# A change to a kernel

A Trainium2 kernel in raw Bass. Each change is traced through the code before it is run; then its result is given, and at the end why.

## The inputs

The reference program's inputs, by name, type and shape:

~~~text
x: float32 [32, 64, 1024]
cond_128: float32 [32, 128]
L0_cond_W0: float32 [128, 128]
L0_cond_b0: float32 [128]
L0_cond_W1: float32 [128, 128]
L0_cond_b1: float32 [128]
L0_cond_W2: float32 [128, 8]
L0_cond_b2: float32 [8]
L0_cond_weight: float32 [8, 64, 64, 1]
L0_cond_bias_k: float32 [8, 64]
L0_ffn_W_base: float32 [1024, 1024]
L0_ffn_gate_W: float32 [8, 1024]
L0_ffn_A: float32 [8, 8, 1024]
L0_ffn_B: float32 [8, 1024, 8]
~~~

## The kernel

This version passes the check below. Parts that the changes do not touch are left out, as marked.

~~~python
import concourse.bass as bass
from concourse import mybir
from contextlib import ExitStack
F32 = mybir.dt.float32
F32R = mybir.dt.float32r
U32 = mybir.dt.uint32
I32 = mybir.dt.int32
ACT = mybir.ActivationFunctionType
ALU = mybir.AluOpType
AX = mybir.AxisListType
P = 128
BATCH, CH, D = 32, 64, 1024
TOK = BATCH * CH
TILES = TOK // P
PAIRS = TILES // 2
KC = D // P
K = 8
E, R = 8, 8
ER = E * R
SCALING = 2.0
HID = 128
GZ = E + ER
OG = P // K // 2
# ... lines 24 to 35 stand in the diff
NCOL = GZ + D
assert sum(WIDTH) == NCOL
SKIP = [GZ, 0, 0]
OUT0 = [0, WIDTH[0] - GZ, WIDTH[0] - GZ + WIDTH[1]]
OUTN = [WIDTH[0] - GZ, WIDTH[1], WIDTH[2]]
# ... lines 41 to 47 left out
PIECES = G * KC // PC
PER_G = KC // PC
WARM = 10
def build(nc, x, xt, wext, wn, bt, small, out):
    x_t = x.rearrange("b c h -> (b c) h").rearrange("(t p) h -> t p h", p=P)
    out_t = out.rearrange("b c h -> (b c) h").rearrange("(t p) h -> t p h", p=P)
    with ExitStack() as ctx:
        def sb(name, shape, dt=F32):
            return ctx.enter_context(nc.sbuf_tensor(name, shape, dt))
        def ps(name):
            return ctx.enter_context(nc.psum_tensor(name, [P, 512], F32))
        def sem(name):
            return ctx.enter_context(nc.semaphore(name))
        def over(name, shape, at, dt=F32):
            return nc.alloc_sbuf_tensor_at(name, shape, dt, offset=at)
# ... lines 63 to 67 left out
        u2 = over("u2", [P, WB], raw_at + 8192)
        u3 = over("u3", [P, WB], raw_at + 9664)
        lora2 = over("lora2", [P, 2, ER], raw_at + 11136)
        late_at = raw_at + 4 * KC * WIDTH[0]
        s_raw = [over(f"s_raw{n}", [P, D // 2], late_at + 2048 * n) for n in range(2)]
        c22 = over("c22", [P, WB], late_at + 4096)
        S_AT = {1: 5568, 2: 19328, 3: 9664, 4: 15232}
        s_hi = {n: over(f"s{n}_hi", [P, D // 2], late_at + at, F32R) for n, at in S_AT.items()}
        s_lo = {n: over(f"s{n}_lo", [P, D // 2], late_at + at + 2048, F32R) for n, at in S_AT.items()}
        zl_hi = over("zl_hi", [P, WB], late_at + S_AT[1], F32R)
        zl_lo = over("zl_lo", [P, WB], late_at + S_AT[1] + 1472, F32R)
        small_at = late_at + 13760
        zg = over("zg", [P, 2, GZ], small_at)
        top2 = over("top2", [P, 2, 8], small_at + 576)
        top2_at = over("top2_at", [P, 2, 8], small_at + 640, U32)
        onehot2 = over("onehot2", [P, 2, 2, E], small_at + 704)
        gate_w = over("gate_w", [P, 2, 2, E], small_at + 960)
        gate2 = over("gate2", [P, 2, E], small_at + 1216)
        ratio2 = over("ratio2", [P, 2, 1], small_at + 1280)
        denom2 = over("denom2", [P, 2, 1], small_at + 1312)
        weight2 = over("weight2", [P, 2, 2], small_at + 1344)
        w_hi = sb("w_hi", [P, KC * NCOL], F32R)
# ... lines 90 to 102 stand in the diff
        par = sb("par", [P, C_ALL])
        b_hi = over("b_hi", [P, D], par_at, F32R)
        b_lo = sb("b_lo", [P, D], F32R)
        xt_raw = sb("xt_raw", [P, 2, D])
        xt_hi = sb("xt_hi", [P, 2, D], F32R)
        xt_lo = sb("xt_lo", [P, 2, D], F32R)
        z_hi = sb("z_hi", [P, NCOL], F32R)
        z_lo = sb("z_lo", [P, NCOL], F32R)
        out_sb = sb("out_sb", [P, 2, D])
# ... lines 112 to 118 stand in the diff
        ones_32 = sb("ones_32", [P, P])
        att_max = sb("att_max", [BATCH, 1])
        att_exp = sb("att_exp", [BATCH, K])
        att_sum = sb("att_sum", [BATCH, 1])
# ... lines 123 to 125 left out
        att_diag = sb("att_diag", [P, OG, TILES])
        ident32 = sb("ident32", [BATCH, BATCH])
        group_mask = sb("group_mask", [P, REP])
        ident = sb("ident", [P, P])
# ... lines 130 to 141 left out
        gate = sb("gate", [P, E])
        lora = sb("lora", [P, ER])
        lora_split = sb("lora_split", [P, 2, ER], F32R)
# ... lines 145 to 152 stand in the diff
        s_ps = ps("s_ps")
        mlp_loaded = sem("mlp_loaded")
        par_loaded = sem("par_loaded")
# ... lines 156 to 162 left out
        consts = sem("consts")
        ones_ready = sem("ones_ready")
        ones32_ready = sem("ones32_ready")
# ... lines 166 to 175 left out
        bias_ready = sem("bias_ready")
        agg_mm = sem("agg_mm")
        agg_ready = sem("agg_ready")
        w0_hi_ready = sem("w0_hi_ready")
# ... lines 180 to 186 stand in the diff
        bias_t_hi_ready = sem("bias_t_hi_ready")
        bias_t_lo_ready = sem("bias_t_lo_ready")
        row_zeroed = sem("row_zeroed")
# ... lines 190 to 209 left out
        tt_mm = sem("tt_mm")
        tt_copied = sem("tt_copied")
        bb_hi = sem("bb_hi")
# ... lines 213 to 225 stand in the diff
        x_lo_ready = sem("x_lo_ready")
        x0_hi_ready = sem("x0_hi_ready")
        x1_hi_ready = sem("x1_hi_ready")
# ... lines 229 to 239 left out
        main_done = sem("main_done")
# ... lines 241 to 243 left out
        agg_banks = [o_ps[1], o_ps[2], t_ps, z_ps[2]]
# ... lines 245 to 249 left out
        T_RAW = {1: 4, 2: 10, 3: 8, 4: 6}
# ... lines 251 to 257 left out
        def x_half(half):
            return slice(half * D // 2, (half + 1) * D // 2)
# ... lines 260 to 269 left out
        def _(sp):
            def load_xt(t, parity):
                sp.dma_start(xt_raw[:, parity, :], xt[t]).then_inc(xt_loaded[parity], 16)
            def load_xn(t, parity):
                sp.dma_start(x_nat[:, parity, :], x_t[t]).then_inc(xn_loaded[parity], 16)
            def load_x01(t, half):
                cols = x_half(half)
                sp.dma_start(xt_raw[:, t, cols], xt[t][:, cols]).then_inc((x0_loaded, x1_loaded)[t][half], 16)
            def load_w(n):
                sp.dma_start(piece(w_raw, n), piece(wext, n)).then_inc(w_loaded[n], 16)
# ... lines 280 to 282 left out
            sp.dma_start(par[:, 0:C_MLP], small[:, 0:C_MLP]).then_inc(mlp_loaded, 16)
# ... lines 284 to 288 left out
            sp.dma_start(par[:, C_MLP:C_ALL], small[:, C_MLP:C_ALL]).then_inc(par_loaded, 16)
            for n in range(PER_G, PIECES):
                load_w(n)
            for half in range(2):
                sp.dma_start(out_sb[half * ER:(half + 1) * ER, 0, :], bt).then_inc(bt_loaded, 16)
            sp.wait_ge(x01_lo_ready, 3)
            load_xt(2, 0)
            sp.wait_ge(w_lo_ready, PER_G)
            sp.wait_ge(g_part_ready, 1)
            load_xn(0, 0)
            load_xn(1, 1)
            def load_wn(n):
                sp.dma_start(w_nat[:, n % NAT, :], wn[n * P:(n + 1) * P, :]).then_inc(wn_loaded[n % NAT], 16)
            for n in range(NAT):
                load_wn(n)
            sp.wait_ge(x01_lo_ready, 4)
            load_xt(3, 1)
            for n in range(NAT, KC):
                sp.wait_ge(r_step, n - NAT + 1)
                load_wn(n)
            def load_rows(t):
                for row, src in ((ROW_HI, bias_t_hi), (ROW_HI + 1, bias_t_lo), (ROW_LO, bias_t_hi)):
                    sp.dma_start(lora_b[row:row + 1, t % 2, :].bitcast(F32),
                                 src[t:t + 1, :].bitcast(F32)).then_inc(row_loaded[t % 2], 16)
            def step(j, parity, keep=False):
                t = 2 * j + parity
                sp.wait_ge(evacuated, G * t)
                if not keep:
# ... lines 317 to 324 stand in the diff
            sp.wait_ge(x_lo_ready, 2)
            load_xt(5, 1)
            for t in range(2):
                sp.wait_ge(late_biased, t + 1)
                sp.dma_start(out_t[t], out_sb[:, t, :]).then_inc(out_stored[t], 16)
            step(1, 1)
            step(2, 0)
            def store(t, lo, hi):
                sp.dma_start(out_t[t][:, lo:hi], out_sb[:, t % 2, lo:hi]).then_inc(out_stored[t % 2], 16)
            for j in range(J0, PAIRS):
                q, e, f = j - J0, 2 * j, 2 * j + 1
                if j < PAIRS - 1:
                    sp.wait_ge(s_added, NS * q + 4)
                    load_xt(e + 2, 0)
                    sp.wait_ge(xx_lo, 2 * q + 1)
                    load_xt(f + 2, 1)
                    for t, at in ((e, 3), (f, 6)):
                        sp.wait_ge(emptied, NO * q + at)
                        store(t, 0, D)
# ... lines 344 to 346 left out
            sp.wait_ge(emptied, done + 2)
            store(e, 0, OUT0[2])
            sp.wait_ge(emptied, done + 4)
            store(f, 0, OUT0[2])
            sp.wait_ge(emptied, done + 5)
            store(f, OUT0[2], D)
            sp.wait_ge(emptied, done + 6)
            store(e, OUT0[2], D)
            sp.wait_ge(out_stored[0], (PAIRS + 1) * 16)
            sp.wait_ge(out_stored[1], (PAIRS + 1) * 16)
        @block.gpsimd
        def _(pool):
            nc.gpsimd.memset(ones[:, :], 1.0).then_inc(consts, 1)
            nc.gpsimd.memset(ones_r[:, :].bitcast(F32), 1.0).then_inc(ones_ready, 1)
            nc.gpsimd.memset(ident32[:, :], 0.0).then_inc(consts, 1)
            nc.gpsimd.memset(group_mask[:, :], 1.0).then_inc(consts, 1)
            nc.gpsimd.memset(ident[:, :], 0.0).then_inc(consts, 1)
            nc.gpsimd.memset(ones_32[:, :], 1.0).then_inc(ones32_ready, 1)
            nc.gpsimd.memset(blk_hi[:, :, :].bitcast(U32), 0).then_inc(zeros_ready, 1)
            nc.gpsimd.memset(blk_lo[:, :, :].bitcast(U32), 0).then_inc(zeros_ready, 1)
            pool.wait_ge(consts, 4)
            nc.gpsimd.affine_select(out=ident32[:, :], in_=ident32[:, :], compare_op=ALU.not_equal, fill=1.0,
                                    base=0, pattern=[[-1, BATCH]], channel_multiplier=1).then_inc(consts, 1)
            nc.gpsimd.affine_select(out=group_mask[:, :], in_=group_mask[:, :], compare_op=ALU.is_ge, fill=0.0,
                                    base=0, pattern=[[-K, REP]], channel_multiplier=1).then_inc(consts, 1)
            pool.wait_ge(consts, 6)
            nc.gpsimd.affine_select(out=group_mask[:, :], in_=group_mask[:, :], compare_op=ALU.is_ge, fill=0.0,
                                    base=K - 1, pattern=[[K, REP]], channel_multiplier=-1).then_inc(consts, 1)
            nc.gpsimd.affine_select(out=ident[:, :], in_=ident[:, :], compare_op=ALU.not_equal, fill=1.0,
                                    base=0, pattern=[[-1, P]], channel_multiplier=1).then_inc(consts, 1)
# ... lines 377 to 392 stand in the diff
                cols = x_half(half)
                act.wait_ge(x1_loaded[half], 16)
                nc.scalar.activation(xt_hi[:, 1, cols], xt_raw[:, 1, cols],
                                     ACT.Copy).then_inc((x1_hi_ready, x_hi_ready)[half], 1)
            def x_high(j, parity, first=False):
                t = 2 * j + parity
                act.wait_ge(xt_loaded[parity], j * 16)
                act.wait_ge(z_done, z_place(0, G - 1) if first else G * (t - 1))
                nc.scalar.activation(xt_hi[:, parity, :], xt_raw[:, parity, :], ACT.Copy).then_inc(x_hi_ready, 1)
            def w_high(n):
                act.wait_ge(w_loaded[n], 16)
                nc.scalar.activation(piece(w_hi, n), piece(w_raw, n), ACT.Copy).then_inc(w_hi_ready, 1)
            def z_high(t, g, first=False):
                act.wait_ge(z_done, z_place(t, g))
                if not first:
                    act.wait_ge(o_done, G * (t - 1) + g + 1)
                nc.scalar.activation(z_cols(z_hi, g), z_at(t, g)[:, 0:WIDTH[g]], ACT.Copy).then_inc(z_hi_ready, 1)
            def block_high(t, parity, first=False):
                if not first:
                    act.wait_ge(o_done, G * (t - 1))
                for s in range(2):
                    rows = slice(CH * s, CH * (s + 1))
                    nc.scalar.activation(blk_hi[rows, parity, rows],
                                         agg[rows, bass.ds(t, 1), :].rearrange("p t c -> p (t c)"),
                                         ACT.Copy).then_inc(blk_hi_ready, 1)
# ... lines 418 to 434 stand in the diff
                nc.scalar.activation(lora_b[0:ER, t % 2, :], t_ps[0:ER, 0:P], ACT.Copy).then_inc(lora_t_ready, 1)
            def t_high(n, h):
                dst, src = (t_hi[n][:, h * 2 * WB:(h + 1) * 2 * WB], T_RAW[n]) if n != 3 else (piece(w_hi, 8 + h), 8)
                nc.scalar.activation(dst, piece(w_raw, src + h), ACT.Copy).then_inc(t_hi_ready, 1)
            def step(j, parity, sums=False):
                t = 2 * j + parity
                z_high(t - 1, 2)
                lora_copy(t - 1)
# ... lines 443 to 450 stand in the diff
                    t_high(2, 0)
                    t_high(2, 1)
                z_high(t, 1)
                ratio_exp(t)
                if sums:
                    act.wait_ge(t_add, 2)
                    t_high(1, 0)
# ... lines 458 to 464 stand in the diff
                act.wait_ge(gate_step, GATE_STEPS * t + 3)
                nc.scalar.activation(ratio[:, 0:1], top[:, 0:1], ACT.Exp, bias=top[:, 1:2],
                                     scale=-1.0).then_inc(ratio_ready, 1)
            def gelu(layer, at):
                act.wait_ge(mlp_mm, layer + 1)
                nc.scalar.activation(act_g[:, layer, :], s_ps[:, BATCH * layer:BATCH * (layer + 1)], ACT.Gelu,
                                     bias=par[:, at:at + 1]).then_inc(mlp_g, 1)
# ... lines 472 to 480 left out
            nc.scalar.activation(att_exp[:, :], s_ps[0:BATCH, 64:64 + K], ACT.Exp, bias=att_max[:, 0:1],
                                 accum_out=att_sum[:, 0:1]).then_inc(att_exped, 1)
# ... lines 483 to 485 left out
            w_high(2 * PER_G)
            for g in range(NG // AGG_BANK):
                act.wait_ge(agg_mm, g + 1)
# ... lines 489 to 504 stand in the diff
            act.wait_ge(bt_loaded, 32)
            nc.scalar.activation(b_hi[:, :], out_sb[:, 0, :], ACT.Copy).then_inc(b_hi_ready, 1)
            z_high(0, 2, first=True)
            x_high(1, 0, first=True)
            z_high(1, 0)
            row_sum(0)
            lora_copy(0)
            block_high(1, 1, first=True)
            row_sum(1)
            z_high(1, 1)
            row_sum(2)
            row_sum(3)
            ratio_exp(1)
# ... lines 518 to 525 stand in the diff
            def ss_high(q, n):
                act.wait_ge(s_added, NS * q + n)
                nc.scalar.activation(s_hi[n][:, :], s_raw[n % 2 if n != 4 else 1][:, :], ACT.Copy).then_inc(s_hi_ready, 1)
            def xx_high(j, parity):
                act.wait_ge(xt_loaded[parity], j * 16)
                nc.scalar.activation(xt_hi[:, parity, :], xt_raw[:, parity, :], ACT.Copy).then_inc(xx_hi, 1)
            def bb_high(t, parity):
                for s in range(2):
                    rows = slice(CH * s, CH * (s + 1))
                    nc.scalar.activation(blk_hi[rows, parity, rows],
                                         agg[rows, bass.ds(t, 1), :].rearrange("p t c -> p (t c)"),
                                         ACT.Copy).then_inc(bb_hi, 1)
            def tt_copy(q, i):
                act.wait_ge(tt_mm, 2 * q + 2)
                cols = slice(P * i, P * (i + 1))
                nc.scalar.activation(lora_t[:, i, :], bank_z[:, cols], ACT.Copy).then_inc(tt_copied, 1)
                nc.scalar.activation(lora_b[0:ER, i, :], bank_z[0:ER, cols], ACT.Copy).then_inc(tt_copied, 1)
            def pair(j, first=False, last=False):
                q = j - J0
                if first:
                    z_high(2 * J0 - 1, 2)
                    lora_copy(2 * J0 - 1)
                    act.wait_ge(z_done, G * 2 * J0)
# ... lines 549 to 558 left out
                if first:
                    act.wait_ge(o_done, G * (2 * J0 - 1) + 1)
                zz_high(q, 1, bank_z[:, 0:WIDTH[0]], 0)
                if first:
                    act.wait_ge(o_done, G * (2 * J0 - 1))
# ... lines 564 to 569 left out
                if first:
                    act.wait_ge(t_lo_ready, 6)
                    ss_high(q, 1)
                    act.wait_ge(o_done, G * 2 * J0)
# ... lines 574 to 582 left out
                nc.scalar.activation(u2[:, :], bank_a[:, 0:WB], ACT.Copy).then_inc(p1_copied, 1)
# ... lines 584 to 594 left out
                if last:
                    act.wait_ge(u_done, NU * q + 3)
                    act.wait_ge(p_done, NP * q + 3)
                    nc.scalar.activation(zl_hi[:, :], c22[:, :], ACT.Copy).then_inc(last_hi, 1)
# ... lines 599 to 615 left out
        def _(dve):
            def x_low(t, half):
                cols = x_half(half)
                nc.vector.tensor_tensor(xt_lo[:, t, cols], xt_raw[:, t, cols],
                                        xt_hi[:, t, cols].bitcast(F32), ALU.subtract).then_inc(x01_lo_ready, 1)
            def w_low(n):
                dve.wait_ge(w0_hi_ready if n < 2 else w_hi_ready, n + 1 if n < 2 else n - 1)
                nc.vector.tensor_tensor(piece(w_lo, n), piece(w_raw, n), piece(w_hi, n).bitcast(F32),
                                        ALU.subtract).then_inc(w_lo_ready, 1)
            def z_low(t, g):
                dve.wait_ge(z_hi_ready, G * t + g + 1)
                nc.vector.tensor_tensor(z_cols(z_lo, g), z_at(t, g)[:, 0:WIDTH[g]], z_cols(z_hi, g).bitcast(F32),
                                        ALU.subtract).then_inc(z_lo_ready, 1)
            def block_low(t, parity):
                dve.wait_ge(blk_hi_ready, 2 * t + 2)
                for s in range(2):
                    rows = slice(CH * s, CH * (s + 1))
                    nc.vector.tensor_tensor(blk_lo[rows, parity, rows],
                                            agg[rows, bass.ds(t, 1), :].rearrange("p t c -> p (t c)"),
                                            blk_hi[rows, parity, rows].bitcast(F32),
                                            ALU.subtract).then_inc(blk_lo_ready, 1)
            def x_low_next(t, parity):
# ... lines 638 to 650 stand in the diff
                nc.vector.scalar_tensor_tensor(logits[:, :], w_gate[:, 0:E], bias[:, bass.ds(t, 1)],
                                               o_ps[0][:, 0:E], ALU.mult, ALU.add).then_inc(gate_step, 1)
                dve.wait_ge(gate_step, base + 1)
                nc.vector.scalar_tensor_tensor(z_a[:, :], w_gate[:, E:GZ], bias[:, bass.ds(t, 1)],
                                               o_ps[0][:, E:GZ], ALU.mult, ALU.add).then_inc(gate_step, 1)
                nc.vector.max(top[:, :], logits[:, :]).then_inc(gate_step, 1)
                dve.wait_ge(ratio_ready, t + 1)
                nc.vector.tensor_scalar(denom[:, :], ratio[:, :], 1.0, 1.0 / SCALING,
                                        ALU.add, ALU.mult).then_inc(gate_step, 1)
# ... lines 660 to 667 left out
                nc.vector.tensor_tensor(weight[:, 1:2], weight[:, 0:1], ratio[:, :],
                                        ALU.mult).then_inc(gate_step, 1)
                dve.wait_ge(gate_step, base + 7)
                nc.vector.tensor_scalar(gate_a[:, :], onehot[:, 0, :], weight[:, 0:1], None,
                                        ALU.mult).then_inc(gate_step, 1)
                dve.wait_ge(gate_step, base + 9)
                nc.vector.scalar_tensor_tensor(gate[:, :], onehot[:, 1, :], weight[:, 1:2], gate_a[:, :],
                                               ALU.mult, ALU.add).then_inc(gate_step, 1)
                dve.wait_ge(gate_step, base + 10)
                nc.vector.tensor_tensor(lora[:, :].rearrange("p (e r) -> p e r", r=R),
                                        z_a[:, :].rearrange("p (e r) -> p e r", r=R),
                                        gate[:, :, None].to_broadcast([P, E, R]),
                                        ALU.mult).then_inc(gate_step, 1)
# ... lines 681 to 683 left out
                nc.vector.tensor_tensor(lora_split[:, 1, :], lora[:, :], lora_split[:, 0, :].bitcast(F32),
                                        ALU.subtract).then_inc(gate_step, 1)
            def add_out(j, parity, first=False, groups=range(G)):
# ... lines 687 to 690 left out
                for g in groups:
                    cols = slice(OUT0[g], OUT0[g] + OUTN[g])
                    dve.wait_ge(main_done, G * t + g + 1)
                    nc.vector.tensor_tensor(out_sb[:, parity, cols], o_ps[g][:, SKIP[g]:SKIP[g] + OUTN[g]],
                                            x_nat[:, parity, cols], ALU.add).then_inc(evacuated, 1)
            def late_bias(t):
                nc.vector.scalar_tensor_tensor(out_sb[:, t, :], w_sum[:, :], bias[:, t:t + 1], out_sb[:, t, :],
                                               ALU.mult, ALU.add).then_inc(late_biased, 1)
            def t_sum(n, h):
                a, b = {1: (8, 4), 3: (10, 8), 2: (10, 4), 4: (6, 10)}[n]
                nc.vector.tensor_tensor(piece(w_raw, T_RAW[n] + h), piece(w_raw, a + h), piece(w_raw, b + h),
                                        ALU.subtract).then_inc(t_add, 1)
            def t_low(n, h):
                dve.wait_ge(t_hi_ready, {1: 0, 2: 2, 4: 4, 3: 6}[n] + h + 1)
                hi, lo = (t_hi[n], t_lo[n]) if n != 3 else (w_hi, w_lo)
                at = slice(h * 2 * WB, (h + 1) * 2 * WB) if n != 3 else slice(KC * FIRST[2] + h * 2 * WB,
                                                                            KC * FIRST[2] + (h + 1) * 2 * WB)
                nc.vector.tensor_tensor(lo[:, at], piece(w_raw, T_RAW[n] + h), hi[:, at].bitcast(F32),
                                        ALU.subtract).then_inc(t_lo_ready, 1)
            def step(j, parity, early=False, late=False, last=False):
# ... lines 711 to 718 stand in the diff
                x_low_next(t + 1, 1 - parity)
# ... lines 720 to 729 stand in the diff
                    t_low(1, 1)
                z_low(t, 1)
                gating(t)
                if early:
# ... lines 734 to 742 left out
            def x0_high(half):
                cols = x_half(half)
                dve.wait_ge(x0_loaded[half], 16)
                nc.vector.tensor_copy(xt_hi[:, 0, cols], xt_raw[:, 0, cols]).then_inc(x0_hi_ready, 1)
# ... lines 747 to 769 left out
            nc.vector.tensor_scalar(att_rep[:, :, :], att_exp[:, None, :].to_broadcast([BATCH, REP, K]),
                                    att_inv[:, 0:1], None, ALU.mult).then_inc(att_step, 1)
            w_low(3)
            dve.wait_ge(att_mm, 1)
            nc.vector.tensor_copy(att_t[:, :], s_ps[:, 96:96 + BATCH]).then_inc(att_step, 1)
            dve.wait_ge(att_step, 4)
            dve.wait_ge(consts, 7)
            for s in range(2):
                rows = slice(CH * s, CH * (s + 1))
                att_s = att_t[rows, :].rearrange("p (t s) -> p t s", s=2)[:, :, s]
                nc.vector.tensor_tensor(att_diag[rows, :, :],
                                        group_mask[rows, OG * s:OG * (s + 1), None].to_broadcast([CH, OG, TILES]),
                                        att_s[:, None, :].to_broadcast([CH, OG, TILES]),
                                        ALU.mult).then_inc(diag_ready, 1)
            nc.vector.tensor_reduce(g_part[:, :],
                                    w_raw[:, 0:KC * WIDTH[0]].rearrange("p (k c) -> p c k", k=KC)[:, 0:GZ, :],
                                    AX.X, ALU.add).then_inc(g_part_ready, 1)
            for n in range(PER_G, 2 * PER_G):
                w_low(n)
            dve.wait_ge(bias_mm, 1)
# ... lines 790 to 806 stand in the diff
            gating(0)
            dve.wait_ge(b_hi_ready, 1)
            nc.vector.tensor_tensor(b_lo[:, :], out_sb[:, 0, :], b_hi[:, :].bitcast(F32),
                                    ALU.subtract).then_inc(b_lo_ready, 1)
            def first_tile_out(g):
                cols = slice(OUT0[g], OUT0[g] + OUTN[g])
                dve.wait_ge(main_done, g + 1)
                nc.vector.tensor_tensor(out_sb[:, 0, cols], o_ps[g][:, SKIP[g]:SKIP[g] + OUTN[g]],
                                        x_nat[:, 0, cols], ALU.add).then_inc(evacuated, 1)
# ... lines 816 to 830 left out
            def zz_low(n, src, g):
                dve.wait_ge(zz_hi, n)
                nc.vector.tensor_tensor(z_cols(z_lo, g), src, z_cols(z_hi, g).bitcast(F32),
                                        ALU.subtract).then_inc(zz_lo, 1)
# ... lines 835 to 840 left out
            def ss_low(q, n):
                dve.wait_ge(s_hi_ready, NS * q + n)
                nc.vector.tensor_tensor(s_lo[n][:, :], s_raw[n % 2 if n != 4 else 1][:, :],
                                        s_hi[n][:, :].bitcast(F32), ALU.subtract).then_inc(s_lo_ready, 1)
            def xx_low(n, parity):
                dve.wait_ge(xx_hi, n)
                nc.vector.tensor_tensor(xt_lo[:, parity, :], xt_raw[:, parity, :],
                                        xt_hi[:, parity, :].bitcast(F32), ALU.subtract).then_inc(xx_lo, 1)
            def bb_low(q, t, parity):
                dve.wait_ge(bb_hi, 4 * q + 2 * parity + 2)
                for s in range(2):
                    rows = slice(CH * s, CH * (s + 1))
                    nc.vector.tensor_tensor(blk_lo[rows, parity, rows],
                                            agg[rows, bass.ds(t, 1), :].rearrange("p t c -> p (t c)"),
                                            blk_hi[rows, parity, rows].bitcast(F32),
                                            ALU.subtract).then_inc(bb_lo, 1)
            def empty(n, bank, parity, g):
                dve.wait_ge(ll_done, n)
                cols = slice(OUT0[g], OUT0[g] + OUTN[g])
                nc.vector.tensor_tensor(out_sb[:, parity, cols], bank[:, SKIP[g]:SKIP[g] + OUTN[g]],
                                        x_nat[:, parity, cols], ALU.add).then_inc(emptied, 1)
            def gating2(q, j, first):
                base = GG * q
                banks = (o_ps[0], bank_f0)
                def biased(i, cols):
                    nc.vector.scalar_tensor_tensor(zg[:, i, cols], w_gate[:, cols], bias[:, bass.ds(2 * j + i, 1)],
                                                   banks[i][:, cols], ALU.mult, ALU.add).then_inc(gg_step, 1)
# ... lines 868 to 879 left out
                nc.vector.tensor_scalar(denom2[:, :, :], ratio2[:, :, :], 1.0, 1.0 / SCALING,
                                        ALU.add, ALU.mult).then_inc(gg_step, 1)
# ... lines 882 to 888 left out
                nc.vector.tensor_tensor(weight2[:, :, 1:2], weight2[:, :, 0:1], ratio2[:, :, :],
                                        ALU.mult).then_inc(gg_step, 1)
                dve.wait_ge(gg_step, base + 12)
                nc.vector.tensor_tensor(gate_w[:, :, :, :], onehot2[:, :, :, :],
                                        weight2[:, :, :, None].to_broadcast([P, 2, 2, E]),
                                        ALU.mult).then_inc(gg_step, 1)
# ... lines 895 to 898 left out
                nc.vector.tensor_tensor(lora2[:, :, :].rearrange("p i (e r) -> p i e r", r=R),
                                        zg[:, :, E:GZ].rearrange("p i (e r) -> p i e r", r=R),
                                        gate2[:, :, :, None].to_broadcast([P, 2, E, R]),
                                        ALU.mult).then_inc(gg_step, 1)
# ... lines 903 to 907 left out
                nc.vector.tensor_tensor(split2[:, :, 1, :], lora2[:, :, :], split2[:, :, 0, :].bitcast(F32),
                                        ALU.subtract).then_inc(gg_step, 1)
            def u_step(out, a, b):
                nc.vector.tensor_tensor(out[:, :], a[:, :], b[:, 0:WB], ALU.add).then_inc(u_done, 1)
            def pair(j, first=False, last=False):
# ... lines 913 to 970 left out
                if last:
                    dve.wait_ge(last_hi, 1)
                    nc.vector.tensor_tensor(zl_lo[:, :], c22[:, :], zl_hi[:, :].bitcast(F32),
                                            ALU.subtract).then_inc(last_lo, 1)
# ... lines 975 to 1000 left out
        def _(pe):
            def z_group(t, parity, g, chunks=range(KC), by_piece=False, bank_free=False):
                if not bank_free:
                    pe.wait_ge(z_lo_ready, G * (t - 1) + g + 1)
# ... lines 1005 to 1015 left out
            def o_group(t, parity, g, bank_free=False, start=True):
                pe.wait_ge(z_hi_ready, G * t + g + 1)
                if g == 0:
                    pe.wait_ge(blk_lo_ready, 2 * (t + 1))
                if not bank_free:
                    pe.wait_ge(evacuated, G * (t - 1) + g + 1)
# ... lines 1022 to 1026 left out
                pe.wait_ge(z_lo_ready, G * t + g + 1)
                nc.tensor.matmul(dst, blk_hi[:, parity, :], z_cols(z_lo, g), start=False, stop=not start,
                                 skip_group_check=True).then_inc(o_done, 1)
            def lora_pair(dst, i, cols):
                nc.tensor.matmul(dst, lora_t[:, i, :], b_hi[:, cols], start=False, stop=False, skip_group_check=True)
                return nc.tensor.matmul(dst, lora_b[:, i, :], b_lo[:, cols], start=False, stop=True,
                                        skip_group_check=True)
            def lora_groups(t):
# ... lines 1035 to 1037 left out
                for g in range(G):
                    cols = slice(OUT0[g], OUT0[g] + OUTN[g])
                    dst = o_ps[g][:, SKIP[g]:SKIP[g] + OUTN[g]]
                    lora_pair(dst, t % 2, cols).then_inc(main_done, 1)
            def transpose_lora(t):
# ... lines 1043 to 1056 stand in the diff
                if sums:
# ... lines 1058 to 1075 stand in the diff
                for _ in range(n):
                    nc.tensor.matmul(t_ps[:, :], ones_r[:, :], ones_r[:, None, :].to_broadcast([P, 4, P]),
                                     start=True, stop=True)
            def mlp_layer(layer, at, x_in):
                nc.tensor.matmul(s_ps[:, BATCH * layer:BATCH * (layer + 1)], par[:, at:at + HID], x_in,
                                 start=True, stop=True).then_inc(mlp_mm, 1)
            def first_z(t, q):
                dst = z_at(t, 0)[:, 0:WIDTH[0]]
                pe.wait_ge(x01_lo_ready, 1 + t + 2 * (q // 2))
                pe.wait_ge(w0_hi_ready if q < 2 else w_hi_ready, q + 1 if q < 2 else q - 1)
                for k in range(PC * q, PC * (q + 1)):
                    nc.tensor.matmul(dst, xt_hi[:, t, k * P:(k + 1) * P], w_cols(w_hi, 0, k),
                                     start=(k == 0), stop=False)
                    nc.tensor.matmul(dst, xt_lo[:, t, k * P:(k + 1) * P], w_cols(w_hi, 0, k), start=False, stop=False)
                pe.wait_ge(w_lo_ready, q + 1)
                for k in range(PC * q, PC * (q + 1)):
                    last = nc.tensor.matmul(dst, xt_hi[:, t, k * P:(k + 1) * P], w_cols(w_lo, 0, k),
                                            start=False, stop=(k == KC - 1))
                if q == PER_G - 1:
                    last.then_inc(z_done, 1)
            pe.wait_ge(ones_ready, 1)
            warm(WARM)
            first_z(0, 0)
            pe.wait_ge(mlp_loaded, 16)
            mlp_layer(0, C_W0, par[:, C_EMB:C_EMB + BATCH])
            first_z(1, 0)
            pe.wait_ge(mlp_g, 1)
            mlp_layer(1, C_W1, act_g[:, 0, :])
            first_z(0, 1)
            pe.wait_ge(mlp_g, 2)
            pe.wait_ge(consts, 1)
            nc.tensor.matmul(s_ps[0:BATCH, 64:64 + K], act_g[:, 1, :], par[:, C_W2:C_W2 + K],
                             start=True, stop=False)
            nc.tensor.matmul(s_ps[0:BATCH, 64:64 + K], ones[:, :], par[0:1, C_B2:C_B2 + K],
                             start=False, stop=True).then_inc(mlp_mm, 1)
            first_z(1, 1)
            first_z(0, 2)
            first_z(1, 2)
            pe.wait_ge(att_step, 3)
            pe.wait_ge(consts, 5)
# ... lines 1116 to 1126 stand in the diff
                mm = nc.tensor.matmul(agg_banks[g // AGG_BANK][:, at:at + OG * TILES],
                                      par[:, C_WL + P * g:C_WL + P * (g + 1)],
                                      att_diag[:, :, :].rearrange("p o t -> p (o t)"), start=True, stop=True)
# ... lines 1130 to 1144 stand in the diff
            pe.wait_ge(ident_ready, 1)
            transpose_lora(0)
            z_group(1, 1, 1, chunks=range(KC - 2, KC), bank_free=True)
            o_group(0, 0, 2, bank_free=True)
            pe.wait_ge(b_lo_ready, 1)
            pe.wait_ge(row_zeroed, 1)
            lora_groups(0)
            z_group(1, 1, 2, chunks=range(PC))
# ... lines 1153 to 1161 stand in the diff
                dst = (bank_z, bank_c)[parity][:, 0:WIDTH[0]]
                for k in chunks:
                    hi = xt_hi[:, parity, k * P:(k + 1) * P]
                    lo = xt_lo[:, parity, k * P:(k + 1) * P]
                    nc.tensor.matmul(dst, hi, w_cols(w_hi, 0, k), start=(k == 0), stop=False)
                    nc.tensor.matmul(dst, hi, w_cols(w_lo, 0, k), start=False, stop=False)
                    mm = nc.tensor.matmul(dst, lo, w_cols(w_hi, 0, k), start=False, stop=(k == KC - 1))
                if k == KC - 1:
                    mm.then_inc(zz_done, 1)
            def x_part(parity, half):
                cols = lambda k: slice((HK * half + k) * P, (HK * half + k + 1) * P)
                return lambda k: (xt_hi[:, parity, cols(k)], xt_lo[:, parity, cols(k)])
# ... lines 1174 to 1197 left out
            def lora_out(bank, parity, g):
                cols = slice(OUT0[g], OUT0[g] + OUTN[g])
                lora_pair(bank[:, SKIP[g]:SKIP[g] + OUTN[g]], parity, cols).then_inc(ll_done, 1)
            def pair(j, first=False, last=False):
                q = j - J0
                if first:
                    pe.wait_ge(x_lo_ready, 2 * J0 - 1)
                    pe.wait_ge(z_lo_ready, G * (2 * J0 - 1) + 1)
# ... lines 1206 to 1230 left out
                if first:
                    pe.wait_ge(z_lo_ready, G * 2 * J0)
# ... lines 1233 to 1236 left out
                if first:
                    pe.wait_ge(evacuated, G * (2 * J0 - 1) + 1)
# ... lines 1239 to 1261 left out
                if first:
                    pe.wait_ge(evacuated, G * 2 * J0)
# ... lines 1264 to 1289 left out
def kernel(**inputs):
    import numpy as np
    import concourse.bacc as bacc
# ... lines 1293 to 1295 left out
    wt = np.concatenate([a["L0_ffn_gate_W"], a["L0_ffn_A"].reshape(ER, D), a["L0_ffn_W_base"]], axis=0).T
    wt = wt.reshape(KC, P, NCOL).transpose(1, 0, 2)
    wext = np.concatenate([wt[:, :, f:f + n].reshape(P, KC * n) for f, n in zip(FIRST, WIDTH)], axis=1)
    bt = a["L0_ffn_B"].transpose(0, 2, 1).reshape(ER, D)
# ... lines 1300 to 1309 left out
    wl = a["L0_cond_weight"].reshape(K, NG, OG, CH).transpose(2, 0, 1, 3).reshape(CH, NG, CH)
    for s in range(2):
        view = small[CH * s:CH * (s + 1), C_WL:C_ALL]
# ... lines 1313 to 1319 stand in the diff
    out = nc.dram_tensor("out_0", (BATCH, CH, D), mb.dt.float32, kind="ExternalOutput").ap()
    build(nc, *aps, out)
    r = run_bass_kernel_spmd(nc, [arrays], core_ids=[0])
    return r.results[0]["out_0"]
~~~

## The check

Each version is built for the chip and then run in the instruction-level simulator with its race detector on. The run must end, and the outputs must be finite and agree with the reference within bounds. A version can fail by a data race, a semaphore race, a deadlock, NaN or inf, wrong values, a read of memory that it has not written, or a refusal by the build. The simulator fills memory that was never written with NaN and refuses most reads of bytes that still belong to an earlier tile. The race detector takes semaphore waits and drains, with what follows from them, as order. Queue order serves between TensorE's matmuls and transposes, except in the row-tile case below; on another engine it does not order a compute instruction's write after an earlier compute instruction's read, whatever the distance. It also counts as data races, when nothing orders them, two engines on one PSUM bank and 32-partition quadrant, reads included; two matmuls from different row tiles of one tiling mode into one bank and quadrant; and two Pool instructions in which different Q7 cores both read or both write the same 16 partitions, the cores being counted from each operand's start partition. A wait on an engine's compute instruction covers its earlier compute instructions. Most reads of SBUF or PSUM bytes last written under another tensor's name are refused, padding included.

## Change 1, to the kernel above

~~~diff
--- before.py
+++ after.py
@@ -24,12 +24,13 @@
 NG = CH // OG
 REP = P // K
 AGG_BANK = 2
-GS = 160
+GS = 256
 WB = 366
 HK = 4
 TS = 256
 ROW_HI, ROW_LO = 64, 96
-NAT = 3
+NAT = 6
+ROWS = TILES + KC
 G = 3
 WIDTH = [364, 366, 366]
 FIRST = [0, 364, 730]
@@ -90,13 +91,11 @@
         w_lo = sb("w_lo", [P, KC * NCOL], F32R)
         nat_at = place()
         w_nat = sb("w_nat", [P, NAT, D])
-        w_sum = over("w_sum", [P, D], nat_at + 8192)
+        w_sum = over("w_sum", [P, D], nat_at + 4 * 3 * D)
         t_hi = {1: sb("t1_hi", [P, HK * WB], F32R), 2: sb("t2_hi", [P, HK * WB], F32R),
                 4: over("t4_hi", [P, HK * WB], nat_at, F32R)}
         t_lo = {1: sb("t1_lo", [P, HK * WB], F32R), 2: sb("t2_lo", [P, HK * WB], F32R),
                 4: over("t4_lo", [P, HK * WB], nat_at + 4 * HK * WB, F32R)}
-        r_col = sb("r_col", [P, KC])
-        r_diag = sb("r_diag", [P, KC, P])
         g_part = sb("g_part", [P, GZ])
         w_gate = sb("w_gate", [P, GZ])
         par_at = place()
@@ -112,7 +111,7 @@
         agg = sb("agg", [P, TILES, CH])
         blk_hi = sb("blk_hi", [P, 2, P], F32R)
         blk_lo = sb("blk_lo", [P, 2, P], F32R)
-        bias = sb("bias", [P, TILES])
+        bias = sb("bias", [P, ROWS])
         act_g = sb("act_g", [P, 2, BATCH])
         ones = sb("ones", [1, BATCH])
         ones_r = sb("ones_r", [P, P], F32R)
@@ -145,8 +144,10 @@
         lora_t = sb("lora_t", [P, 2, P], F32R)
         lora_b = sb("lora_b", [P, 2, P], F32R)
         split2 = sb("split2", [P, 2, 2, ER], F32R)
-        bias_t_hi = sb("bias_t_hi", [TILES, P], F32R)
-        bias_t_lo = sb("bias_t_lo", [TILES, P], F32R)
+        bias_t_hi = sb("bias_t_hi", [ROWS, P], F32R)
+        bias_t_lo = sb("bias_t_lo", [ROWS, P], F32R)
+        bias_t_32 = sb("bias_t_32", [ROWS, P])
+        r_dram = nc.dram_tensor("row_sums", (KC, P), F32, kind="Internal").ap()
         z_ps = [ps(f"z_ps{g}") for g in range(G)]
         o_ps = [ps(f"o_ps{g}") for g in range(G)]
         t_ps = ps("t_ps")
@@ -180,7 +181,6 @@
         w_hi_ready = sem("w_hi_ready")
         w_lo_ready = sem("w_lo_ready")
         g_part_ready = sem("g_part_ready")
-        g_sum_mm = sem("g_sum_mm")
         g_sum_ready = sem("g_sum_ready")
         late_biased = sem("late_biased")
         bias_t_mm = sem("bias_t_mm")
@@ -213,13 +213,12 @@
         bb_lo = sem("bb_lo")
         last_hi = sem("last_hi")
         last_lo = sem("last_lo")
-        row_hi_ready = sem("row_hi_ready")
-        row_lo_ready = sem("row_lo_ready")
         wn_loaded = [sem(f"wn_loaded{n}") for n in range(NAT)]
         r_step = sem("r_step")
-        diag_step = sem("diag_step")
-        sum_mm = sem("sum_mm")
-        sum_ready = sem("sum_ready")
+        rows_copied = sem("rows_copied")
+        sums_spread = sem("sums_spread")
+        sums_out = sem("sums_out")
+        sums_shared = sem("sums_shared")
         b_hi_ready = sem("b_hi_ready")
         b_lo_ready = sem("b_lo_ready")
         x_hi_ready = sem("x_hi_ready")
@@ -317,8 +316,20 @@
                     sp.dma_start(out_t[t - 1], out_sb[:, 1 - parity, :]).then_inc(out_stored[1 - parity], 16)
                 load_xn(t + 1, 1 - parity)
                 load_rows(t + 1)
+            def spread_sums():
+                sp.wait_ge(main_done, 2 * G)
+                r_hi, r_lo = bias_t_hi[TILES:ROWS, :].bitcast(F32), bias_t_lo[TILES:ROWS, :].bitcast(F32)
+                for row, src in ((ROW_HI, r_hi), (ROW_HI + 1, r_hi), (ROW_LO, r_lo)):
+                    sp.dma_start(b_lo[row:row + 1, :].bitcast(F32), src).then_inc(sums_spread, 16)
+            def share_sums():
+                sp.wait_ge(sums_out, 16)
+                sp.dma_start(w_sum[:, :], r_dram.rearrange("n c -> (n c)").partition_broadcast(P)).then_inc(sums_shared, 16)
             sp.wait_ge(bias_t_lo_ready, 1)
+            sp.wait_ge(rows_copied, 1)
+            sp.dma_start(r_dram, bias_t_32[TILES:ROWS, :]).then_inc(sums_out, 16)
+            spread_sums()
             step(0, 1, keep=True)
+            share_sums()
             step(1, 0, keep=True)
             sp.wait_ge(x_lo_ready, 1)
             load_xt(4, 0)
@@ -377,16 +388,9 @@
             nc.gpsimd.iota(expert_i[:, :], pattern=[[1, E]], base=0, channel_multiplier=0).then_inc(consts, 1)
             pool.wait_ge(consts, 9)
             nc.gpsimd.tensor_copy(expert_no[:, :], expert_i[:, :]).then_inc(expert_ready, 1)
-            def diagonal(n):
-                pool.wait_ge(r_step, n + 1)
-                nc.gpsimd.tensor_scalar(r_diag[:, n, :], ident[:, :], r_col[:, n:n + 1], None,
-                                        ALU.mult).then_inc(diag_step, 1)
             pool.wait_ge(consts, 8)
             pool.wait_ge(expert_ready, 1)
             nc.gpsimd.memset(lora_b[ROW_HI:P, :, :].bitcast(U32), 0).then_inc(row_zeroed, 1)
-            pool.wait_ge(row_zeroed, 1)
-            for n in range(KC):
-                diagonal(n)
         @block.scalar
         def _(act):
             def x1_high(half):
@@ -418,17 +422,12 @@
             def row_sum(n):
                 act.wait_ge(wn_loaded[n % NAT], 16 * (n // NAT + 1))
                 nc.scalar.activation(w_nat[:, n % NAT, :], w_nat[:, n % NAT, :], ACT.Copy,
-                                     accum_out=r_col[:, n:n + 1]).then_inc(r_step, 1)
-            def sum_copy(h):
-                act.wait_ge(sum_mm, h + 1)
-                act.wait_ge(main_done, 2 * G)
-                cols = x_half(h)
-                nc.scalar.activation(b_lo[ROW_LO:ROW_LO + 1, cols], s_ps[ROW_LO:ROW_LO + 1, :],
-                                     ACT.Copy).then_inc(row_hi_ready, 1)
-                nc.scalar.activation(b_lo[ROW_HI:ROW_HI + 2, cols], s_ps[ROW_HI:ROW_HI + 2, :],
-                                     ACT.Copy).then_inc(row_hi_ready, 1)
-                nc.scalar.activation(w_sum[:, cols], s_ps[:, :],
-                                     ACT.Copy).then_inc(sum_ready, 1)
+                                     accum_out=bias[:, TILES + n:TILES + n + 1]).then_inc(r_step, 1)
+            def rows_copy():
+                act.wait_ge(bias_t_mm, 1)
+                src = s_ps[0:ROWS, TS:TS + P]
+                nc.scalar.activation(bias_t_32[:, :], src, ACT.Copy).then_inc(rows_copied, 1)
+                nc.scalar.activation(bias_t_hi[:, :], src, ACT.Copy).then_inc(bias_t_hi_ready, 1)
             def lora_copy(t):
                 act.wait_ge(lora_t_mm, t + 1)
                 nc.scalar.activation(lora_t[:, t % 2, :], t_ps[:, 0:P], ACT.Copy).then_inc(lora_t_ready, 1)
@@ -443,8 +442,7 @@
                 x_high(j + parity, 1 - parity)
                 z_high(t, 0)
                 if sums:
-                    row_sum(KC - 1)
-                    sum_copy(0)
+                    rows_copy()
                 block_high(t, parity)
                 if not sums:
                     act.wait_ge(t_add, 6)
@@ -458,7 +456,6 @@
                     t_high(1, 1)
                 else:
                     act.wait_ge(t_add, 8)
-                    act.wait_ge(late_biased, 2)
                     t_high(4, 0)
                     t_high(4, 1)
             def ratio_exp(t):
@@ -489,16 +486,13 @@
                 n = AGG_BANK * OG
                 src = agg_banks[g][:, 0:n * TILES].rearrange("p (o t) -> p t o", o=n)
                 nc.scalar.activation(agg[:, :, n * g:n * (g + 1)], src, ACT.Copy).then_inc(agg_ready, 1)
+            nc.scalar.activation(w_gate[:, :], z_ps[2][:, GS:GS + GZ], ACT.Copy).then_inc(g_sum_ready, 1)
             act.wait_ge(zeros_ready, 2)
             act.wait_ge(agg_ready, NG // AGG_BANK)
             block_high(0, 0, first=True)
             for n in range(2 * PER_G + 1, PIECES):
                 w_high(n)
             z_high(0, 1, first=True)
-            act.wait_ge(g_sum_mm, 1)
-            act.wait_ge(bias_t_mm, 1)
-            nc.scalar.activation(bias_t_hi[:, :], s_ps[0:TILES, TS:TS + P], ACT.Copy).then_inc(bias_t_hi_ready, 1)
-            nc.scalar.activation(w_gate[:, :], s_ps[:, GS:GS + GZ], ACT.Copy).then_inc(g_sum_ready, 1)
             act.wait_ge(consts, 8)
             nc.scalar.activation(ident_r[:, :], ident[:, :], ACT.Copy).then_inc(ident_ready, 1)
             ratio_exp(0)
@@ -518,8 +512,8 @@
             row_sum(4)
             row_sum(5)
             row_sum(6)
+            row_sum(KC - 1)
             step(1, 0, sums=True)
-            sum_copy(1)
             step(1, 1)
             def zz_high(q, n, src, g):
                 nc.scalar.activation(z_cols(z_hi, g), src, ACT.Copy).then_inc(zz_hi, 1)
@@ -638,13 +632,10 @@
                 dve.wait_ge(x_hi_ready, t)
                 nc.vector.tensor_tensor(xt_lo[:, parity, :], xt_raw[:, parity, :],
                                         xt_hi[:, parity, :].bitcast(F32), ALU.subtract).then_inc(x_lo_ready, 1)
-            def row_low(h):
-                cols = x_half(h)
-                dve.wait_ge(row_hi_ready, 2 * h + 1)
-                dve.wait_ge(sum_ready, h + 1)
-                nc.vector.tensor_tensor(b_lo[ROW_LO:ROW_LO + 1, cols], s_ps[ROW_LO:ROW_LO + 1, :],
-                                        b_lo[ROW_LO:ROW_LO + 1, cols].bitcast(F32),
-                                        ALU.subtract).then_inc(row_lo_ready, 1)
+            def rows_low():
+                dve.wait_ge(bias_t_hi_ready, 1)
+                nc.vector.tensor_tensor(bias_t_lo[:, :], bias_t_32[:, :], bias_t_hi[:, :].bitcast(F32),
+                                        ALU.subtract).then_inc(bias_t_lo_ready, 1)
             def gating(t):
                 base = GATE_STEPS * t
                 dve.wait_ge(o_done, G * t + 1)
@@ -711,8 +702,7 @@
                 t = 2 * j + parity
                 z_low(t - 1, 2)
                 if late:
-                    row_low(1)
-                    dve.wait_ge(sum_ready, 2)
+                    dve.wait_ge(sums_shared, 16)
                     late_bias(0)
                     dve.wait_ge(evacuated, 2 * G)
                     late_bias(1)
@@ -720,10 +710,11 @@
                 if early:
                     t_sum(3, 0)
                 z_low(t, 0)
+                if early:
+                    rows_low()
                 block_low(t, parity)
                 add_out(j - 1 + parity, 1 - parity, first=early)
                 if early:
-                    row_low(0)
                     t_sum(3, 1)
                 else:
                     t_low(1, 0)
@@ -790,17 +781,13 @@
             for s in range(2):
                 rows = slice(CH * s, CH * (s + 1))
                 src = s_ps[rows, 128:128 + BATCH].rearrange("p (t s) -> p t s", s=2)[:, :, s]
-                nc.vector.tensor_copy(bias[rows, :], src).then_inc(bias_ready, 1)
+                nc.vector.tensor_copy(bias[rows, 0:TILES], src).then_inc(bias_ready, 1)
             z_low(0, 0)
             w_low(2 * PER_G)
             block_low(0, 0)
             for n in range(2 * PER_G + 1, PIECES):
                 w_low(n)
             z_low(0, 1)
-            dve.wait_ge(bias_t_hi_ready, 1)
-            dve.wait_ge(g_sum_ready, 1)
-            nc.vector.tensor_tensor(bias_t_lo[:, :], s_ps[0:TILES, TS:TS + P], bias_t_hi[:, :].bitcast(F32),
-                                    ALU.subtract).then_inc(bias_t_lo_ready, 1)
             dve.wait_ge(expert_ready, 1)
             dve.wait_ge(bias_ready, 2)
             dve.wait_ge(g_sum_ready, 1)
@@ -1043,14 +1030,10 @@
                 pe.wait_ge(gate_step, GATE_STEPS * (t + 1))
                 nc.tensor.matmul(t_ps[:, 0:P], lora_split[:, :, :].rearrange("p a c -> p (a c)"), ident_r[:, :],
                                  start=True, stop=True).then_inc(lora_t_mm, 1)
-            def row_sums(h):
-                if h > 0:
-                    pe.wait_ge(sum_ready, h)
-                    pe.wait_ge(row_lo_ready, h)
-                pe.wait_ge(diag_step, 4 * (h + 1))
-                nc.tensor.matmul(s_ps[:, :], ones_32[:, :],
-                                 r_diag[:, 4 * h:4 * (h + 1), :].rearrange("p n c -> p (n c)"),
-                                 start=True, stop=True).then_inc(sum_mm, 1)
+            def rows_up():
+                pe.wait_ge(r_step, KC)
+                nc.tensor.matmul(s_ps[0:ROWS, TS:TS + P], bias[:, :], ident[:, :],
+                                 start=True, stop=True).then_inc(bias_t_mm, 1)
             def step(j, parity, sums=False, late=False):
                 t = 2 * j + parity
                 pe.wait_ge(x_lo_ready, t - 1)
@@ -1058,18 +1041,16 @@
                     z_group(t, parity, 0, chunks=range(PC))
                     transpose_lora(t - 1)
                     z_group(t, parity, 0, chunks=range(PC, KC), bank_free=True)
+                    rows_up()
                 else:
                     z_group(t, parity, 0)
                 o_group(t - 1, 1 - parity, 2)
                 if late:
-                    pe.wait_ge(row_lo_ready, 2)
-                    pe.wait_ge(row_hi_ready, 4)
+                    pe.wait_ge(sums_spread, 48)
                 lora_groups(t - 1)
                 z_group(t, parity, 1)
                 o_group(t, parity, 0)
                 z_group(t, parity, 2)
-                if sums:
-                    row_sums(1)
                 o_group(t, parity, 1)
                 transpose_lora(t)
             def warm(n):
@@ -1116,11 +1097,14 @@
             nc.tensor.matmul(s_ps[:, 96:96 + BATCH], att_rep[:, :, :].rearrange("b o k -> b (o k)"),
                              ident32[:, :], start=True, stop=True).then_inc(att_mm, 1)
             first_z(0, 3)
+            first_z(1, 3)
             pe.wait_ge(att_step, 4)
             pe.wait_ge(par_loaded, 16)
             nc.tensor.matmul(s_ps[:, 128:128 + BATCH], par[0:K, C_BK:C_BK + P], att_t[0:K, :],
                              start=True, stop=True).then_inc(bias_mm, 1)
-            first_z(1, 3)
+            pe.wait_ge(ones32_ready, 1)
+            pe.wait_ge(g_part_ready, 1)
+            nc.tensor.matmul(z_ps[2][:, GS:GS + GZ], ones_32[:, :], g_part[:, :], start=True, stop=True)
             pe.wait_ge(diag_ready, 2)
             for g in range(NG):
                 at = g % AGG_BANK * OG * TILES
@@ -1130,15 +1114,10 @@
                 if g % AGG_BANK == AGG_BANK - 1:
                     mm.then_inc(agg_mm, 1)
             z_group(0, 0, 1, by_piece=True, bank_free=True)
-            pe.wait_ge(bias_ready, 2)
-            pe.wait_ge(ones32_ready, 1)
-            pe.wait_ge(consts, 8)
-            nc.tensor.matmul(s_ps[0:TILES, TS:TS + P], bias[:, :], ident[:, :], start=True, stop=True).then_inc(bias_t_mm, 1)
-            pe.wait_ge(g_part_ready, 1)
-            nc.tensor.matmul(s_ps[:, GS:GS + GZ], ones_32[:, :], g_part[:, :], start=True, stop=True).then_inc(g_sum_mm, 1)
             pe.wait_ge(agg_ready, NG // AGG_BANK)
             pe.wait_ge(z_lo_ready, 1)
             o_group(0, 0, 0, bank_free=True)
+            pe.wait_ge(g_sum_ready, 1)
             z_group(0, 0, 2, by_piece=True, bank_free=True)
             o_group(0, 0, 1, bank_free=True)
             z_group(1, 1, 1, chunks=range(KC - 2))
@@ -1153,9 +1132,6 @@
             o_group(1, 1, 0)
             z_group(1, 1, 2, chunks=range(PC, KC), bank_free=True)
             o_group(1, 1, 1)
-            pe.wait_ge(g_sum_ready, 1)
-            pe.wait_ge(bias_t_lo_ready, 1)
-            row_sums(0)
             step(1, 0, sums=True)
             step(1, 1, late=True)
             def z_zero(parity, chunks):
@@ -1313,7 +1289,7 @@
         for g in range(NG):
             view[:, P * g + CH * s:P * g + CH * (s + 1)] = wl[:, g]
     xt = a["x"].reshape(TILES, P, KC, P).transpose(0, 3, 2, 1).reshape(TILES, P, D)
-    nc = bacc.Bacc("TRN2", target_bir_lowering=False, num_devices=1)
+    nc = bacc.Bacc("TRN2", target_bir_lowering=False, num_devices=1, dynamic_dma_scratch_size=1024)
     arrays = {"x_in": a["x"], "xt_in": xt, "wext_in": wext, "wn_in": a["L0_ffn_W_base"], "bt_in": bt, "small_in": small}
     arrays = {k: np.ascontiguousarray(v) for k, v in arrays.items()}
     aps = [nc.dram_tensor(k, v.shape, mb.dt.from_np(v.dtype), kind="ExternalInput").ap() for k, v in arrays.items()]
~~~

### Trace

**Step 1, the diff in order.**
- Constants: GS 160→256, NAT 3→6, ROWS = 16+8 = 24.
- w_sum moves to nat_at+12288. r_col and r_diag go.
- bias becomes [P,24]. bias_t_hi/lo become [24,P]. bias_t_32 [24,P] and the DRAM tensor r_dram [8,128] are new.
- Semaphores: g_sum_mm, row_hi/lo_ready, diag_step, sum_mm and sum_ready go. rows_copied, sums_spread, sums_out and sums_shared come.
- SP: r_dram store, spread_sums into b_lo rows 64, 65 and 96, share_sums into w_sum.
- Pool: the diagonals go.
- ACT: row_sum accumulates into bias[:,16+n], rows_copy replaces sum_copy, the w_gate copy reads z_ps[2][:,256:328], and the late_biased wait before t_high(4) goes.
- DVE: rows_low replaces row_low and the old bias_t_lo. The late step waits for sums_shared.
- PE: first_z(1,3) moves up, the g sum goes to z_ps[2], and rows_up replaces the bias transpose and row_sums.
- Builder: dynamic_dma_scratch_size=1024.

**Step 2, w_nat slots.** `load_wn` fills n=0..5 at once. n=6 (slot 0) waits r_step 1 and n=7 (slot 1) waits r_step 2, which are row_sum(0) and row_sum(1). `row_sum(6)` waits wn_loaded[0] ≥ 16·2 = 32, and row_sum(7) waits wn_loaded[1] ≥ 32. Each second load is issued after the first was consumed, so no wait can be met by the wrong increment.

**Step 3, overlays in w_nat.** t4_hi is bytes 0..5856 and t4_lo 5856..11712. w_sum is 12288..16384, exactly slot 3. The dropped late_biased wait guarded an overlap from +8192, and that overlap no longer exists. Can t_high(4) write slots 0 and 1 while ACT's own row_sum(6) or row_sum(7) is unfinished? ACT waits bias_t_mm 1 in rows_copy, and PE issued that matmul after `pe.wait_ge(r_step, KC)`. Closed. The w_sum DMA over slot 3 follows SP's bias_t_lo_ready wait, which descends from r_step 8 by the same chain.

**Step 4, rows_up operands.** Waits removed before the transpose: bias_ready 2, ones32_ready, consts 8. bias[:,0:16] is written by DVE. PE has already run transpose_lora(0), which waits for gate_step from gating(0), and DVE issues that after waiting bias_ready 2. ident comes through `ident_ready`, which ACT raises after consts 8. Columns 16..23 come from r_step 8. All 24 columns are therefore written. Output is s_ps[0:24,256:384], one bank, fp32 with start=True. Earlier readers of s_ps (gelu, att_max, att_exp, the att_t copy, the bias copies) are behind semaphores PE already passed.

**Step 5, g sum in z_ps[2].** agg_banks[3] is z_ps[2]. Groups 6 and 7 use at = 0 and 128, width OG·TILES = 8·16 = 128, so columns 0..255. The g sum uses 256..327. Does agg's start=True destroy it? The Trainium skill's PSUM page says first_mm clears written bits over the bank, not data, and all these are complete single-matmul groups. ACT reads it after agg_mm 4, which comes from a later PE instruction. z_group(0,0,2) waits both agg_ready and `g_sum_ready`, so no PE write meets either read. g_part and ones_32 are awaited at the matmul.

**Step 6, moved first_z(1,3).** It needs x01_lo_ready 4, the value first_z(1,2) already waited for, and the w semaphores of first_z(0,3). PE later waits g_part_ready. DVE produces that before its own wait for bias_mm, and PE has issued bias_mm by then. No cycle.

**Step 7, s_ps afterwards.** ACT reads it twice in rows_copy. rows_low reads bias_t_32, not PSUM. PE passes `sums_spread, 48` only after SP saw bias_t_lo_ready, which follows bias_t_hi_ready, the second read. The printed rest of step(1,0) does not name s_ps. The definition of z_at is left out, but the old code held full-width sums in s_ps at that point.

**Step 8, SP order and deadlock.** SP blocks on bias_t_lo_ready, now produced in DVE's step(1,0). DVE needs ACT's z_high(2,0) and rows_copy. Those need PE's z_group(2,0,0) and rows_up, and rows_up needs row_sum(7), whose load was issued earlier. xt tiles 2 and 3 are already loaded. spread_sums then waits main_done 6, which is lora_groups(1) in the same PE step. Does lora_groups(1) need row_loaded? Its head is left out, but SP never issues load_rows(0) or load_rows(1). SP next loads rows for tile 2, needed only in PE step(1,1). share_sums depends on nothing in DVE step(1,1), so the chain ends.

**Step 9, spread data.** bias[p,16+n] is the sum of row 128n+p. Transposed it is row 16+n, column p, so flattening [8,128] gives channel 128n+p, the column order of b_lo. Products are bias_hi·r_hi, bias_lo·r_hi and bias_hi·r_lo, as with the old rows. Both sides are bitcast to F32, so no cast is asked of SP. The destination is [1,1024] and the source [8,128]: 1024 elements each, source partitions in dim 0. The Trainium skill does not say whether a builder wants equal shapes; this stays a residual risk. main_done 6 puts the writes after the reads of b_lo for tiles 0 and 1, and PE waits for all three DMAs.

**Step 10, late_bias.** sums_out 16 orders the r_dram write before its read, which the DMA page requires rather than queue order. late_bias(0) reads out_sb[:,0,:], written by DVE itself. The old explicit chain is gone, but SP waited `evacuated, G * t` = 3 in step(0,1) before share_sums, so sums_shared carries that order. late_bias(1) has evacuated 6.

**Step 11, other removed waits.** ACT's main_done 6 is gone. lora_copy(2) still waits lora_t_mm 3, which is behind lora_groups(0) and lora_groups(1) on PE. With the diagonals gone, Pool's row_zeroed wait guards nothing, and PE keeps its own.

**Step 12, space.** w_nat +12288, r_diag −4096, r_col −32, bias +32, bias_t_32 +512: net +8704 bytes. The scratch shrinks from 16 KiB to 1 KiB, 15360 bytes, more than the growth. Every printed DMA is issued from SP, which keeps no descriptor ring in SBUF.

**Step 13, weighing.** No ordering or value fault was found. The riskiest new access is the w_sum and b_lo refill, closed by `sp.wait_ge(main_done, 2 * G)`, `sp.wait_ge(sums_out, 16)`, `dve.wait_ge(sums_shared, 16)` and `pe.wait_ge(sums_spread, 48)`. The remaining doubt is a builder refusal over the unequal DMA shapes or the scratch argument. The forecast is that it should pass.

Verdict before the run: it passes the check (chance of passing: 83 in 100).

### Result

The version passed the check. It also gave the right result on a Trainium2 chip.

## Why change 1 passed

A near version failed with a data race:

~~~text
PsumBankConflict: PSUM bank conflict (core 0): DVE READ(s_ps) and the earlier Activation READ(s_ps) both use PSUM bank 7, partitions 0-31, and nothing orders them: the earlier instruction is Activation instruction #51 and engine DVE is only synchronized with Activation instructions through #50.
Prior Instruction I-381 : ACT Activation out=[dt.float32@bias_t_32_set:[[128, 24], [1, 128]]] in=[dt.float32@s_ps_set+256:[[512, 24], [1, 128]], 0, 1, 0] func=ActivationFunctionType.Copy  update:S[rows_copied]++1
[cut]
~~~

From that version to this one:

~~~diff
--- before.py
+++ after.py
@@ -25,5 +25,5 @@
 REP = P // K
 AGG_BANK = 2
-GS = 160
+GS = 256
 WB = 366
 HK = 4
@@ -427,6 +427,6 @@
                 act.wait_ge(bias_t_mm, 1)
                 src = s_ps[0:ROWS, TS:TS + P]
+                nc.scalar.activation(bias_t_32[:, :], src, ACT.Copy).then_inc(rows_copied, 1)
                 nc.scalar.activation(bias_t_hi[:, :], src, ACT.Copy).then_inc(bias_t_hi_ready, 1)
-                nc.scalar.activation(bias_t_32[:, :], src, ACT.Copy).then_inc(rows_copied, 1)
             def lora_copy(t):
                 act.wait_ge(lora_t_mm, t + 1)
@@ -635,5 +635,5 @@
             def rows_low():
                 dve.wait_ge(bias_t_hi_ready, 1)
-                nc.vector.tensor_tensor(bias_t_lo[:, :], s_ps[0:ROWS, TS:TS + P], bias_t_hi[:, :].bitcast(F32),
+                nc.vector.tensor_tensor(bias_t_lo[:, :], bias_t_32[:, :], bias_t_hi[:, :].bitcast(F32),
                                         ALU.subtract).then_inc(bias_t_lo_ready, 1)
             def gating(t):
~~~

The tightest place is the split of the transposed rows in `s_ps`. ACT reads it twice in `rows_copy`, and DVE needs the same values for the low part. In the near version `bias_t_hi` was copied first and `bias_t_32` second, while `rows_low` waited only for `bias_t_hi_ready` 1 and then read `s_ps[0:ROWS, TS:TS + P]`. That wait covers the hi copy but not the later one. The message names this pair: the ACT instruction updating `rows_copied` (#51) against a DVE read of bank 7, with DVE synchronised only through #50.

The passing version changes both ends. `rows_low` reads `bias_t_32`, so DVE leaves the bank alone. The `bias_t_32` copy now comes first, so `dve.wait_ge(bias_t_hi_ready, 1)`, on the later ACT instruction, also covers the write of `bias_t_32`. With only the source changed, DVE could read `bias_t_32` before it was written (not run). The third difference, `GS`, has no part in the reported race. With 160 the g sum would stand in columns 160..231 of `z_ps[2]`, and the later matmul of group 7 overwrites columns 128..255 before ACT copies `w_gate`: a separate fault in the values, which the printed message does not report. With 256 it stands in columns 256..327, as step 5 counts.

The deciding rules are two. Two engines may not touch one bank and 32-partition quadrant unordered, reads included: the message and the Trainium skill's PSUM page agree, the page having measured ScalarE-read with VectorE-read as an error and mostly wrong data. A wait on an engine's compute instruction covers its earlier compute instructions: that is the check's rule. What the near version does on a chip is not run.

The trace in hindsight. Step 7 decided it: "rows_low reads bias_t_32, not PSUM" removes the DVE read that the near version raced on. It left one link out: `rows_low` waits for `bias_t_hi_ready`, not `rows_copied`, so its read of `bias_t_32` is safe only because that copy stands first in `rows_copy`. Step 13 put the greatest risk in the `w_sum` and `b_lo` refill instead. The pass settles the doubts of steps 9 and 13: the builder accepted the [8,128] source against the [1,1024] row, and the 1024 scratch argument. Steps 7 and 8 touch left-out lines (`z_at`, the head of `lora_groups`) and say so. The 8704 net bytes of step 12 recount correctly.

To carry over. When several copies leave one PSUM bank and another engine waits on only one of them, check that the awaited copy is the last on its engine, and whether the waiting engine reads the bank or an SBUF copy that the wait covers.
